# A change to a kernel

A Trainium2 kernel in raw Bass. Each change is traced through the code before it is run; then its result is given, and at the end why.

## The inputs

The reference program's inputs, by name, type and shape:

~~~text
x: float32 [512, 512]
src: int32 [8192]
dst: int32 [8192]
edge_attr_8: float32 [8192, 8]
L0_gnn_Wq: float32 [512, 512]
L0_gnn_bq: float32 [512]
L0_gnn_Wk: float32 [512, 512]
L0_gnn_bk: float32 [512]
L0_gnn_Wv: float32 [512, 512]
L0_gnn_bv: float32 [512]
L0_gnn_Wo: float32 [512, 512]
L0_gnn_bo: float32 [512]
L0_gnn_ln1_g: float32 [512]
L0_gnn_ln1_b: float32 [512]
L0_gnn_ln2_g: float32 [512]
L0_gnn_ln2_b: float32 [512]
L0_gnn_W1: float32 [512, 1024]
L0_gnn_b1: float32 [1024]
L0_gnn_W2: float32 [1024, 512]
L0_gnn_b2: float32 [512]
L1_gnn_W_l: float32 [512, 512]
L1_gnn_b_l: float32 [512]
L1_gnn_W_r: float32 [512, 512]
L1_gnn_gamma: float32 [512]
L1_gnn_beta: float32 [512]
L2_gnn_W1: float32 [512, 1024]
L2_gnn_b1: float32 [1024]
L2_gnn_W2: float32 [1024, 512]
L2_gnn_b2: float32 [512]
L3_gnn_eps: float32 []
L3_gnn_W1: float32 [512, 512]
L3_gnn_b1: float32 [512]
L3_gnn_W2: float32 [512, 512]
L3_gnn_b2: float32 [512]
L3_gnn_gamma: float32 [512]
L3_gnn_beta: float32 [512]
~~~

## The kernel

This version passes the check below. Parts that the changes do not touch are left out, as marked.

~~~python
from collections import namedtuple
from contextlib import ExitStack
import concourse.bass as bass
from concourse import mybir
ALU = mybir.AluOpType
ACT = mybir.ActivationFunctionType
AX = mybir.AxisListType
F32 = mybir.dt.float32
F32R = mybir.dt.float32r
BF16 = mybir.dt.bfloat16
F16 = mybir.dt.float16
I32 = mybir.dt.int32
U16 = mybir.dt.uint16
P = 128
N = 512
D = 512
F = 1024
H = 8
HP = H // 2
DH = D // H
E = 8192
NT = N // P
FT = F // P
ET = E // P
BW = 14
NBK = -(-N // BW)
KW = H + 1
BROWS = BW * KW
# ... lines 29 to 35 stand in the diff
RING = 2
ACC = 4
STAGES = 3
FIXED = SLOTS - GROUP
MAX_TRIPS = -(-(ET * NBK - FIXED) // GROUP)
FLOOR = -3e38
ENDS, PICK, NEEDS = 130, 200, 400
# ... lines 43 to 45 left out
UNITS = NT * H // 2
HELD = 8
W_SHIFT = 60.0
TINY = 1e-37
COLS = {}
for _name, _tiles in (("bq", NT), ("bk", NT), ("ln1_g", NT), ("ln1_b", NT), ("ln2_g", NT), ("ln2_b", NT),
                      ("b1_0", FT), ("b_l", NT), ("gamma1", NT), ("beta1", NT), ("b1_2", FT), ("b1_3", NT)):
    COLS[_name] = (sum(t for _, t in COLS.values()), _tiles)
N_COLS = sum(t for _, t in COLS.values())
ROWS = ("bv", "bo", "b2_0", "b2_2", "b2_3", "gamma3", "beta3")
Place = namedtuple("Place", ("full", "rounded"))
def gnn_kernel(nc, x, src, dst, bias, eps, cols, rows, wq, wk, wv, wo, w1_0, w2_0,
               wl_t, wr_t, w1_2, w2_2, w1_3t, w2_3t, out):
    ctx = ExitStack()
    with ctx:
        def sb(name, shape, dt=F32):
            return ctx.enter_context(nc.sbuf_tensor(name, shape, dt))
        def sb_rounded(name, shape):
            at = nc.sbuf_base
            assert at % 32 == 0
# ... lines 66 to 70 left out
        ident = sb("ident", [P, P])
# ... lines 72 to 74 left out
        t_sb, t_sb_r = sb_rounded("t_sb", [P, NT, N])
        q_t, q_t_r = sb_rounded("q_t", [P, NT, N])
        k_t, k_t_r = sb_rounded("k_t", [P, NT, N])
        v_sb, v_sb_r = sb_rounded("v_sb", [P, NT, H, DH + 1])
        c1, c1_r = sb_rounded("c1", [P, NT, N])
        wide, wide_r = sb_rounded("wide", [P, FT, N])
        big, big_r = sb_rounded("big", [P, NT * KW, N])
# ... lines 82 to 84 left out
        bmax = sb("bmax", [P, H])
        bmax_all = sb("bmax_all", [P, H])
        iota_f = sb("iota_f", [P, N])
        ident_b = sb("ident_b", [P, P], BF16)
        before = sb("before", [P, P])
        loop_i = sb("loop_i", [P, P])
        ones = sb("ones", [P, P])
        picked = sb("picked", [P, 2, SLOTS])
        slot1 = sb("slot1", [P, SLOTS])
# ... lines 94 to 100 left out
        rows_u = sb("rows_u", [1, SLOTS], U16)
# ... lines 102 to 108 left out
        low_col = sb("low_col", [P, NT, H])
# ... lines 110 to 122 left out
        rcnt_sb = sb("rcnt_sb", [P, N])
        steps = rcnt_sb[:, 0:1 + SLOTS]
# ... lines 125 to 128 left out
        for name, words in (("mask", SLOTS * BW), ("bias", HP * P), ("src", P), ("dst", P), ("low", P),
                            ("hot", SLOTS), ("pick", 2 * SLOTS), ("order", 2 * ET)):
            cuts[name] = late[:, at:at + words]
            at += words
        mask = cuts["mask"].bitcast(BF16).rearrange("p (s a w) -> p s a w", a=2, w=BW)
# ... lines 134 to 142 left out
        low_f = z_flat[0:ET, 256:256 + NBK + 1]
# ... lines 144 to 148 left out
        stage = z_sb[:, 0:STAGES, :]
        wp = wslot_r[:, 3, :, :].rearrange("p t n -> p (t n)")[:, 0:SLOTS * 2 * KW].rearrange(
            "p (s a k) -> p s a k", a=2, k=KW)
        st_ring = c1_r[:, :, :].rearrange("p t n -> p (t n)")[:, 0:RING * GROUP * 2 * BROWS].rearrange(
            "p (g a w k) -> p g a w k", g=RING, w=BW, k=KW)
        hot_ring = wide_r[:, 0:RING * GROUP, :].rearrange("p (g s) n -> p g s n", g=RING)
        c2 = wslot[:, 0, :, :]
        by_head = big[:, :, :].rearrange("p (t k) n -> p t k n", k=KW)
        counts = by_head[:, :, H, :]
        warm = ident_b[:, :].unsqueeze(1).broadcast_to([P, N // P, P])
        no_edge = t_sb
        q_hi, q_lo, k_lo = x_sb_r, q_t_r, k_t_r
        k_hi = wslot_r[:, 0, :, :]
        held_e = wide
# ... lines 163 to 169 left out
        LAST_BANKS = (3, 0, 1, 2)
# ... lines 171 to 183 left out
        def colp(name, t):
            a, _ = COLS[name]
# ... lines 186 to 188 left out
        acc = ctx.enter_context(nc.psum_tensor("acc", [P, ACC * N], F32))
        bank = [acc[:, i * N:(i + 1) * N] for i in range(ACC)]
        bank += [ctx.enter_context(nc.psum_tensor(f"bank{i}", [P, N], F32)) for i in range(ACC, 8)]
        S = {name: sem(name) for name in (
# ... lines 193 to 202 left out
            "picks_ready", "rows_ready", "picks_mm", "weights_mm", "weights_read", "round_steps", "built", "pair_mm", "pair_steps",
            "evacuated", "staged", "b_out0", "b_out1", "b_out2", "c2_in", "qkv_mm",
            "qkv_ready",
            "c1_ready", "no_edge_ready", "bv_in", "b_ready", "qk_steps", "st_mm", "lows_found", "e_ready", "e_turned",
            "p_ready", "pv_mm", "x_again", "att_ready", "wo_mm", "ff1_mm",
            "ff1_ready", "ff2_mm", "deg_mm", "deg_diag", "deg_parts", "deg_std", "third_added", "loop_steps", "c2_turned", "c2_ready",
# ... lines 209 to 211 left out
        parts, made = {}, {"hi_scalar": 0, "lo_vector": 0}
        for name, tiles in (("att", NT), ("ff_in", NT), ("ff_mid", FT), ("h1", NT), ("h1_t", NT), ("mean", NT), ("y", NT),
                            ("gcn_in", NT), ("gcn_mid", FT), ("gcn_out", NT), ("h3", NT), ("gin_in", NT),
                            ("gin_mid", NT)):
            hi_by, lo_by = "scalar", "vector"
            hi_by, lo_by = "hi_" + hi_by, "lo_" + lo_by
# ... lines 218 to 232 stand in the diff
            return 16 * sum(len(block_parts(i)) for i in range(k, b, STAGES))
        block = ctx.enter_context(nc.Block())
        @block.sync
        def _(sp):
            for t in range(NT):
                sp.dma_start(x_sb[:, t, :], x[t * P:(t + 1) * P, :]).then_inc(S[f"x_in{t}"], 16)
# ... lines 239 to 242 left out
            for b in range(NBK):
                sp.wait_ge(S["staged"], b + 1)
                for (t, nodes), first, n in block_parts(b):
                    sp.dma_start(by_head[nodes, t, :, :],
                                 stage[first * KW:(first + n) * KW, b % STAGES, :]
                                 ).then_inc(S[f"b_out{b % STAGES}"], 16)
            for k in range(STAGES):
                sp.wait_ge(S[f"b_out{k}"], blocks_out(k, NBK))
            sp.sem_inc(S["b_ready"], 1)
            sp.wait_ge(S["weights_read"], 2)
# ... lines 253 to 257 left out
            sp.dma_start(c2, counts).then_inc(S["c2_in"], 16)
# ... lines 259 to 262 left out
            def load(name, matrix, half=None):
                to = weights[name][0].full
                if half is not None:
                    to = to[:, half * NT:(half + 1) * NT, :]
                elif matrix.shape[1] == F:
                    to = to.rearrange("p (k a) n -> p k (a n)", a=2)
                sp.dma_start(to, k_major(matrix)).then_inc(S[name + "_in"], 16)
# ... lines 270 to 286 left out
        def _(pool):
            nc.gpsimd.iota(steps[:, :], [[1, 1 + SLOTS]], base=0, channel_multiplier=0,
                           allow_small_or_imprecise_dtypes=True).then_inc(S["tables"], 1)
            nc.gpsimd.memset(ident[:, :], 0.0).then_inc(S["pool_order"], 1)
            nc.gpsimd.memset(ones[:, :], 1.0).then_inc(S["pool_order"], 1)
            pool.wait_ge(S["pool_order"], 2)
            nc.gpsimd.affine_select(out=ident[:, :], in_=ident[:, :], compare_op=ALU.not_equal, fill=1.0,
# ... lines 294 to 300 stand in the diff
            nc.gpsimd.memset(pick, 0.0).then_inc(S["pick_zeros"], 1)
            nc.gpsimd.memset(wp[:, :, 0, H:].bitcast(F32), 1.0).then_inc(S["tables"], 1)
            nc.gpsimd.memset(wp[:, :, 1, H:].bitcast(F32), 0.0).then_inc(S["tables"], 1)
            pool.wait_ge(S["lows_ready"], 1)
# ... lines 305 to 313 stand in the diff
            act.dma_start(idx_dst, dst.rearrange("(t p) -> t p", p=P)).then_inc(S["dst_in"], 16)
            act.dma_start(att_b, bias).then_inc(S["bias_in"], 16)
            act.dma_start(idx_src, src.rearrange("(t p) -> t p", p=P)).then_inc(S["src_in"], 16)
            act.dma_start(col[:, :], cols).then_inc(S["cols_in"], 16)
            act.dma_start(gin_c[:, :], eps.rearrange("(a b) -> a b", a=1).partition_broadcast(P)
                          ).then_inc(S["eps_in"], 16)
# ... lines 320 to 323 left out
            def twice(name, t, whole, hi, source, function, done, between=None, **kw):
                nc.scalar.activation(hi.rounded[:, t, :], source, function, **kw).then_inc(S[parts[name][0]], 1)
                if between:
                    between()
                nc.scalar.activation(whole.full[:, t, :], source, function, **kw).then_inc(S[done], 1)
# ... lines 329 to 336 left out
            def ln_relu(n, to, done):
                for t in range(NT):
                    ln_std(n, t)
                    act.wait_ge(S["ln_coef"], n * NT + t + 1)
                    nc.scalar.activation(to[:, t, :], x_sb[:, t, :], ACT.Relu, bias=shift[:, t:t + 1],
                                         scale=rstd[:, t:t + 1]).then_inc(S[done], 1)
            def weight_hi(name, q):
                part = slice(q * FT // 4, (q + 1) * FT // 4)
                lo, hi = weights[name]
                nc.scalar.copy(hi.rounded[:, part, :], lo.full[:, part, :]).then_inc(S[name + "_hi"], 1)
            def to_t(done, banks, to=t_sb, gain=None, offset=None):
                for t in range(NT):
# ... lines 349 to 352 left out
                    nc.scalar.activation(to[:, t, :], bank[banks + t][:, :], ACT.Identity, **kw
                                         ).then_inc(S["t_ready"], 1)
            act.wait_ge(S["eps_column"], 1)
            act.sem_inc(S["evacuated"], 2)
# ... lines 357 to 386 left out
            for q in range(2):
                from_pe = bank[6 + q][:, 0:4 * SLOTS].rearrange("p (h s) -> p s h", h=4)
                nc.scalar.copy(wp[:, 0:SLOTS, 0, 4 * q:4 * q + 4], from_pe).then_inc(S["w_hi"], 1)
# ... lines 390 to 399 left out
            def clear(b):
                nc.scalar.copy(bank[b][0:BROWS, :], zero_c[0:BROWS, :].broadcast_to([BROWS, N])
# ... lines 402 to 410 left out
            for b in range(NBK):
                if b % 8 == 0:
                    _, pairs_end = nc.values_load_multi_w_load_instructions(
                        ends_u[0:1, b:min(b + 8, NBK + 3)], engines=[mybir.EngineType.Activation])
                a = bank[(b + 1) % ACC][0:BROWS, :]
                act.wait_ge(S["pair_mm"], pairs_end[b % 8])
                if b >= STAGES:
                    act.wait_ge(S[f"b_out{b % STAGES}"], blocks_out(b % STAGES, b))
                nc.scalar.copy(stage[0:BROWS, b % STAGES, :], a).then_inc(S["staged"], 1)
                act.wait_ge(S["staged"], b + 1)
                if b >= NBK - ACC:
                    act.sem_inc(S["evacuated"], 1)
                else:
                    nc.scalar.copy(a, zero_c[0:BROWS, :].broadcast_to([BROWS, N])).then_inc(S["evacuated"], 1)
# ... lines 425 to 438 stand in the diff
                    act.wait_ge(S["lows_found"], i + 1)
                    nc.scalar.activation(e, e, ACT.Exp, bias=low_col[:, n // 4, h:h + 1], scale=-1.0
                                         ).then_inc(S["e_ready"], 1)
            def hi_part(name, t, hi, source, function=ACT.Copy, **kw):
                nc.scalar.activation(hi.rounded[:, t, :], source, function, **kw).then_inc(S[parts[name][0]], 1)
            act.wait_ge(S["wo_in"], 16)
            for t in range(NT):
                nc.scalar.copy(c1_hi.rounded[:, t, :], t_lo.full[:, t, :]).then_inc(S["wo_hi"], 1)
# ... lines 447 to 524 left out
        def _(dve):
# ... lines 526 to 535 left out
            def split_lo(name, t, whole, hi, lo=None, ready=None):
                hi_by, before_hi, lo_by, _ = parts[name]
# ... lines 538 to 540 left out
                to = whole if lo is None else lo
                nc.vector.tensor_tensor(to.rounded[:, t, :], whole.full[:, t, :], hi.rounded[:, t, :].bitcast(F32),
                                        ALU.subtract).then_inc(S[lo_by], 1)
            def rest_of(name, t, source, hi, lo, scale=None):
                hi_by, before_hi, lo_by, _ = parts[name]
                dve.wait_ge(S[hi_by], before_hi + t + 1)
                if scale is None:
                    ins = nc.vector.tensor_tensor(lo.rounded[:, t, :], source, hi.rounded[:, t, :].bitcast(F32),
                                                  ALU.subtract)
                else:
                    ins = nc.vector.scalar_tensor_tensor(out=lo.rounded[:, t, :], in0=source, scalar=scale,
# ... lines 552 to 554 left out
            def weight_hi(name, q):
                part = slice(q * FT // 4, (q + 1) * FT // 4)
                lo, hi = weights[name]
                nc.vector.tensor_copy(hi.rounded[:, part, :], lo.full[:, part, :]).then_inc(S[name + "_hi"], 1)
            def weight_lo(name, q, after):
                part = slice(q * FT // 4, (q + 1) * FT // 4)
# ... lines 561 to 564 left out
            def moments(t, source, done):
                link(nc.vector.bn_stats(stats[:, t, :], source[:, t, :]))
                nc.vector.bn_aggr(mv[:, t, :], stats[:, t, :]).then_inc(S[done], 1)
            def ln_coef(n, t, divided=False):
                c = slice(t, t + 1)
# ... lines 570 to 575 left out
            def ln_plain(n, t, source):
                dve.wait_ge(S["ln_coef"], n * NT + t + 1)
                nc.vector.tensor_scalar(z_sb[:, t, :], source[:, t, :], rstd[:, t:t + 1], shift[:, t:t + 1],
# ... lines 579 to 585 left out
            mark(nc.vector.tensor_copy(slot1[:, :], steps[:, 1:1 + SLOTS]))
            mark(nc.vector.tensor_single_scalar(high_f, low_f[:, 0:NBK], float(BW - 1), ALU.add))
# ... lines 588 to 591 left out
            link(nc.vector.tensor_scalar(meets_lo, low_f[:, 0:NBK], tops[:, 0:1], None, ALU.is_le))
# ... lines 593 to 595 left out
            nc.vector.tensor_tensor(upto, before[0:ET, 0:ET], ident[0:ET, 0:ET], ALU.add
                                    ).then_inc(S["meets_ready"], 1)
            mark(nc.vector.tensor_copy(ident_b[:, :], ident[:, :]))
# ... lines 599 to 631 left out
            def slot_table(r, base, c):
                step(base + 1, nc.vector.tensor_scalar(inside[:, c], slot1[0:NBK, c], ends[:, 0:1], None, ALU.is_gt))
# ... lines 634 to 636 left out
            def slot_picks(r, base, c):
                def column(first):
                    return slice(first + c.start, first + c.stop)
                dve.wait_ge(S["slots_mm"], r + 1)
                for a in range(2):
                    half = slice(a * ET, (a + 1) * ET)
                    last = nc.vector.tensor_tensor(pick2[half, a, c], bank[4][half, column(PICK)], slot1[half, c],
                                                   ALU.is_equal)
                last.then_inc(S["picks_ready"], 1)
                nc.vector.tensor_single_scalar(rows_u[:, c], bank[4][0:1, column(NEEDS)], float(NBK + 1),
                                               ALU.add).then_inc(S["rows_ready"], 1)
            def slot_masks(c):
                n = c.stop - c.start
                return nc.vector.tensor_tensor(
                    mask[:, c, :, :], steps[:, 1:1 + BW].unsqueeze(1).unsqueeze(1).broadcast_to([P, n, 2, BW]),
                    picked[:, 1, c].unsqueeze(2).unsqueeze(3).broadcast_to([P, n, 2, BW]), ALU.is_equal)
            def slot_weights(count, c):
                dve.wait_ge(S["w_hi"], 2)
                for q in range(2):
                    from_pe = bank[6 + q][:, 0:4 * SLOTS].rearrange("p (h s) -> p s h", h=4)[:, c, :]
# ... lines 657 to 659 left out
            def chunk_weights(count):
                from_pe = chunk_w.rearrange("p (h s) -> p s h", h=H)
                step(count + 1, nc.vector.tensor_copy(wp[:, chunk, 0, 0:H], from_pe))
                step(count + 2, nc.vector.tensor_tensor(wp[:, chunk, 1, 0:H], from_pe,
                                                        wp[:, chunk, 0, 0:H].bitcast(F32), ALU.subtract))
            whole, early = slice(0, SLOTS), slice(0, RING * GROUP)
            later, chunk = slice(RING * GROUP, SLOTS), slice(FIXED, SLOTS)
            next_masks, last_masks = slice(RING * GROUP, 6 * GROUP), slice(6 * GROUP, SLOTS)
            def slot_columns(r, base, c):
                dve.wait_ge(S["picks_mm"], r + 1)
                step(base + 2, nc.vector.tensor_copy(
                    picked[:, :, c], bank[5][:, 0:2 * SLOTS].rearrange("p (a s) -> p a s", a=2)[:, :, c]))
            def one_hots(u, s0, ks=range(GROUP), freed=None):
                for k in ks:
                    if freed is not None:
# ... lines 675 to 677 left out
            def left_sides(u, s0):
                c = slice(s0, s0 + GROUP)
                nc.vector.tensor_tensor(
                    st_ring[:, u, :, :, :],
                    mask[:, c, :, :].rearrange("p s a w -> p (s a) w").unsqueeze(3).broadcast_to(
                        [P, 2 * GROUP, BW, KW]),
                    wp[:, c, :, :].bitcast(F32).rearrange("p s a k -> p (s a) k").unsqueeze(2).broadcast_to(
                        [P, 2 * GROUP, BW, KW]), ALU.mult).then_inc(S["built"], 1)
# ... lines 686 to 688 left out
            def qkv_out(n):
                t = n % NT
                dve.wait_ge(S["qkv_mm"], n + 1)
                if n < 2 * NT:
                    b = colp("bq" if n < NT else "bk", t)
                    hi, lo = (q_hi, q_lo) if n < NT else (k_hi, k_lo)
                    nc.vector.tensor_scalar(hi[:, t, :], bank[4 + t][:, :], b, None, ALU.add).then_inc(S["qk_steps"], 1)
                    dve.wait_ge(S["qk_steps"], n + 1)
                    ins = nc.vector.scalar_tensor_tensor(out=lo[:, t, :], in0=bank[4 + t][:, :], scalar=b,
                                                         in1=hi[:, t, :].bitcast(F32), op0=ALU.add,
                                                         op1=ALU.subtract)
                else:
                    ins = nc.vector.tensor_tensor(v_sb[:, t, :, 0:DH],
                                                  bank[4 + t][:, :].rearrange("p (h d) -> p h d", h=H),
                                                  rowp("bv").rearrange("p (h d) -> p h d", h=H), ALU.add)
                ins.then_inc(S["qkv_ready"], 1)
# ... lines 705 to 728 left out
            dve.sem_inc(S["weights_read"], 1)
            build(1, 1, GROUP)
            step(8, slot_masks(next_masks))
            link(nc.vector.tensor_scalar(rounds_f[:, :], ends_row[:, NBK - 1:NBK], float(GROUP - 1 - FIXED),
                                         float(GROUP), ALU.add, ALU.max))
            link(nc.vector.tensor_copy(pairs_i[:, :], rounds_f[:, :]))
            mark(nc.vector.tensor_single_scalar(rounds_i[:, :], pairs_i[:, :], GROUP.bit_length() - 1,
# ... lines 736 to 738 left out
            dve.wait_ge(S["cols_in"], 16)
            dve.wait_ge(S["bv_in"], 16)
            settle()
            dve.wait_ge(S["ends_ready"], 1)
            trips = dve.value_load(rounds_i[0:1, 0:1], min_val=1, max_val=MAX_TRIPS)
            for g in range(RING, NG - 1):
# ... lines 745 to 751 stand in the diff
            with nc.vector.Fori(0, trips) as j:
                build(NG - 1, 0, FIXED, j * GROUP + (FIXED - RING * GROUP))
                at = j * 6 + 9
                dve.wait_ge(S["built"], j + NG)
                step(at + 1, nc.vector.tensor_single_scalar(slot1[:, chunk], slot1[:, chunk], float(GROUP), ALU.add))
                slot_table(j + 1, at + 1, chunk)
                slot_picks(j + 1, at + 1, chunk)
                slot_columns(j + 1, at + 1, chunk)
                step(at + 4, slot_masks(chunk), False)
# ... lines 761 to 770 stand in the diff
                m = n // 4
                dve.wait_ge(S["st_mm"], n + 1)
                dve.wait_ge(S["no_edge_ready"], m + 1)
                for a in range(2):
                    i, h = 2 * n + a, 2 * (n % 4) + a
# ... lines 776 to 786 stand in the diff
                    p = by_head[:, :, h, m * P:(m + 1) * P]
                    nc.vector.tensor_tensor(p, bank[4 + a][:, :].rearrange("p (t j) -> p t j", t=NT), p, ALU.mult
                                            ).then_inc(S["p_ready"], 1)
            def normalise(j):
                m, half = j // 2, j % 2
                dve.wait_ge(S["pv_mm"], j + 1)
# ... lines 793 to 799 left out
            def on_diagonal(to, column):
                nc.vector.tensor_tensor(to.rearrange("p (t c) -> p t c", t=NT),
                                        ident[:, :].unsqueeze(1).broadcast_to([P, NT, P]),
                                        column[:, :].unsqueeze(2).broadcast_to([P, NT, P]), ALU.mult
                                        ).then_inc(S["deg_diag"], 1)
            def wo_lo(t):
                dve.wait_ge(S["wo_hi"], t + 1)
                nc.vector.tensor_tensor(t_lo.rounded[:, t, :], t_lo.full[:, t, :],
# ... lines 808 to 814 stand in the diff
                weigh(n)
                if n < 3:
                    edges_out(n + 1)
                if n >= 2 and n % 2 == 0:
                    normalise(n // 2 - 1)
                if n in (5, 7, 9, 11):
                    t = n // 2 - 2
                    nc.vector.tensor_reduce(deg[:, t:t + 1], counts[:, t, :], AX.X, ALU.add
# ... lines 823 to 871 left out
            for t in range(NT):
                link(nc.vector.tensor_copy(c1_hi.rounded[:, t, :], c1[:, t, :]))
                nc.vector.tensor_tensor(c1_lo.rounded[:, t, :], c1[:, t, :], c1_hi.rounded[:, t, :].bitcast(F32),
# ... lines 875 to 896 left out
            for t in range(NT):
                d = slice(t * P, (t + 1) * P)
                mark(nc.vector.tensor_tensor(c1[:, t, d], c1[:, t, d], ident[:, :], ALU.add))
            settle()
            for t in range(NT):
                d = slice(t * P, (t + 1) * P)
                mark(nc.vector.tensor_copy(c1_hi.rounded[:, t, d], c1[:, t, d]))
            settle()
            for t in range(NT):
                d = slice(t * P, (t + 1) * P)
                nc.vector.tensor_tensor(c1_lo.rounded[:, t, d], c1[:, t, d], c1_hi.rounded[:, t, d].bitcast(F32),
# ... lines 908 to 911 left out
            def bn_coefs(t):
                c = slice(t, t + 1)
# ... lines 914 to 926 left out
            def add_column(c):
                dve.wait_ge(S["back_mm"], c + 1)
                d = slice(c * P, (c + 1) * P)
# ... lines 930 to 933 left out
            def add_last(t):
                dve.wait_ge(S["back_mm"], NT + t)
                d = slice(D - P, D)
# ... lines 937 to 982 left out
            link(nc.vector.tensor_scalar(loop_i[:, :], ident[:, :], gin_c[:, 0:1], None, ALU.mult))
            dve.wait_ge(S["c2_in"], 16)
            for t in range(NT):
                d = slice(t * P, (t + 1) * P)
# ... lines 987 to 1025 left out
            for t in range(NT):
                c = slice(t, t + 1)
# ... lines 1028 to 1039 left out
        def _(pe):
            def tile(ap, t):
                return ap[:, t * P:(t + 1) * P]
            def turn(source, first, done):
                for c in range(NT):
                    for t in range(NT):
                        last = nc.tensor.transpose(tile(bank[first + c], t), tile(source[:, t, :], c), ident[:, :])
                    last.then_inc(S[done], 1)
            def turn_by_row(source, first, ready, base, done, between=None):
                for t in range(NT):
                    if between and t == NT // 2:
                        between()
                    pe.wait_ge(S[ready], base + t + 1)
                    for c in range(NT):
                        last = nc.tensor.transpose(tile(bank[first + c], t), tile(source[:, t, :], c), ident[:, :])
                        if t == NT - 1:
                            last.then_inc(S[done], 1)
# ... lines 1057 to 1061 left out
            def product_by_row(banks, lhs, rhs, ready, done):
                terms = list(zip(lhs, rhs))
                for n, (a, r) in enumerate(terms):
                    pe.wait_ge(*ready[n][0])
                    for i in range(2):
                        for m, b in enumerate(banks):
                            nc.tensor.matmul(bank[b][:, :], tile(a[0], m), r[i], start=(n == 0 and i == 0), stop=False)
                for m, b in enumerate(banks):
                    for n, (a, r) in enumerate(terms):
                        if m == 0:
                            pe.wait_ge(*ready[n][1])
                        last = nc.tensor.matmul(bank[b][:, :], tile(a[1], m), r[0], start=False,
                                                stop=(n == len(terms) - 1))
                    last.then_inc(S[done], 1)
            def product_in_parts(banks, lhs, rhs, ready, done, group=1, weight_lo=None, second=None, started=False,
                                 by_tile=0, free={}):
                terms = list(zip(lhs, rhs))
                def highs(m):
                    if second and m == NT:
                        pe.wait_ge(*second)
                    for k, (a, r) in enumerate(terms):
# ... lines 1083 to 1086 left out
                for k, (a, r) in enumerate(terms if by_tile else ()):
# ... lines 1088 to 1094 left out
                for m, b in enumerate(banks):
# ... lines 1096 to 1099 left out
                    for k, (a, r) in enumerate(terms):
# ... lines 1101 to 1103 left out
                        last = nc.tensor.matmul(bank[b][:, :], tile(a[1], m), r[0], start=False,
                                                stop=(k == len(terms) - 1))
                    last.then_inc(S[done], 1)
            def keep_warm(b, n):
                for _ in range(n):
                    nc.tensor.matmul(bank[b][:, :].rearrange("p (a n) -> p a n", a=N // P), ident_b[:, :], warm, start=True, stop=True)
# ... lines 1110 to 1115 left out
            def product(banks, lhs, rhs, done, ready=None, base=0):
                for m, b in enumerate(banks):
                    for k, (a, r) in enumerate(zip(lhs, rhs)):
                        if ready and m == 0:
                            pe.wait_ge(S[ready], base + k + 1)
                        last = nc.tensor.matmul(bank[b][:, :], tile(a, m), r, start=(k == 0),
                                                stop=(k == len(lhs) - 1))
                    last.then_inc(S[done], 1)
            def ks(a, n=NT):
# ... lines 1125 to 1128 left out
            nc.tensor.matmul(bank[5][0:NBK, 0:P], low_f[0:1, 0:NBK], ones[0:1, :], start=True, stop=True
                             ).then_inc(S["lows_mm"], 1)
            nc.tensor.matmul(bank[4][0:NBK, 0:ET], meets, upto, start=True, stop=True)
            nc.tensor.matmul(bank[4][0:NBK, ET:2 * ET], meets, ident[0:ET, 0:ET], start=True, stop=True)
# ... lines 1133 to 1140 left out
            def bias_turned():
                pe.wait_ge(S["bias_top"], 1)
                nc.tensor.transpose(bank[6][0:HP, 0:P], bmax[:, 0:HP], ident[:, :]).then_inc(S["bias_turned"], 1)
            def bias_spread():
                pe.wait_ge(S["bias_column"], 1)
                for a in range(2):
                    last = nc.tensor.matmul(bank[6][a * ET:(a + 1) * ET, P:P + HP],
# ... lines 1148 to 1178 stand in the diff
            qkv += [(bank[4 + t], tile(wslot[:, 1, k, :], t), t_sb[:, k, :], k) for t in range(NT) for k in range(NT)]
            qkv += [(bank[4 + t], tile(t_sb[:, k, :], t), wslot[:, 2, k, :], k) for t in range(NT) for k in range(NT)]
            def qkv_step(n):
                to, left, right, k = qkv[n]
                if n % (NT * NT) == 0:
                    pe.wait_ge(S[("wq_in", "wk_in", "wv_in")[n // (NT * NT)]], 16)
                if k == 0 and n >= NT * NT:
                    pe.wait_ge(S["qkv_ready"], n // NT - NT + 1)
                ins = nc.tensor.matmul(to[:, :], left, right, start=(k == 0), stop=(k == NT - 1))
                if k == NT - 1:
                    ins.then_inc(S["qkv_mm"], 1)
            def choices(s0, n=GROUP):
                _, held = nc.values_load_multi_w_load_instructions(
# ... lines 1192 to 1200 stand in the diff
                        last = nc.tensor.matmul(to, st_ring[:, u, 2 * k + a, :, :].rearrange("p w k -> p (w k)"),
                                                hot_ring[:, u, k, :], start=False, stop=False, skip_group_check=True)
                    last.then_inc(S["pair_mm"], 1)
            def zeros(banks):
                for b in banks:
                    last = nc.tensor.matmul(bank[b].rearrange("p (a n) -> p a n", n=P),
                                            zero_b[:, 0:1].broadcast_to([P, P]), warm, start=True, stop=True)
                return last
            bias_turned()
# ... lines 1210 to 1216 stand in the diff
            keep_warm(3, 8)
            pe.wait_ge(S["round_steps"], 2)
            for i, t in enumerate((0, 2, 1, 3)):
                pe.wait_ge(*((S["z_ready"], t + 1) if t < 2 else (S["z_scalar"], t - 1)))
                for c in range(NT):
                    last = nc.tensor.transpose(tile(bank[Z_BANKS[c]], t), tile(z_sb[:, t, :], c), ident[:, :])
                    if i == NT - 1:
                        last.then_inc(S["turned"], 1)
            for g in range(NG - 1):
                pairs(g, g % RING, held[GROUP * (g % 2):GROUP * (g % 2 + 1)])
                if g == 0:
                    pe.wait_ge(S["t_ready"], NT)
                if g == 1:
                    pe.wait_ge(S["weights_read"], 1)
                for n, after in enumerate(qkv_group):
                    if after == g:
                        qkv_step(n)
                if g % 2 == 1 and g < NG - 2:
                    held = choices((g + 1) * GROUP, 2 * GROUP)
                if g == 2:
                    pe.wait_ge(S["ends_ready"], 1)
                    trips = pe.value_load(rounds_i[0:1, 0:1], min_val=1, max_val=MAX_TRIPS)
# ... lines 1239 to 1247 stand in the diff
                    pe.wait_ge(S["lows_found"], 2 * n - 2)
# ... lines 1249 to 1263 stand in the diff
                        last = nc.tensor.transpose(tile(bank[4 + a], t), tile(held_e[:, i % HELD, :], t), ident[:, :])
                    last.then_inc(S["e_turned"], 1)
            def weighted(n):
# ... lines 1267 to 1272 stand in the diff
                for a in range(2):
                    h = 2 * (n % 4) + a
                    o = bank[6 + half][:, (h % 4) * (DH + 1):(h % 4 + 1) * (DH + 1)]
                    for t in range(NT):
                        last = nc.tensor.matmul(o, by_head[:, t, h, m * P:(m + 1) * P], v_sb[:, t, h, :],
                                                start=(t == 0), stop=(t == NT - 1))
# ... lines 1279 to 1301 stand in the diff
                    weighted(n - 1)
            pe.wait_ge(S["lows_found"], 2 * UNITS)
            for t in range(NT):
                pe.wait_ge(S["att_ready"], 2 * NT - 1 if t == NT - 1 else 2 * t + 2)
                for c in range(NT):
                    if t == NT - 1 and c == NT // 2:
                        pe.wait_ge(S["att_ready"], 2 * NT)
                    last = nc.tensor.transpose(tile(bank[c], t), tile(z_sb[:, t, :], c), ident[:, :])
                    if t == NT - 1:
                        last.then_inc(S["turned"], 1)
# ... lines 1312 to 1337 left out
            for k in range(NT):
                pe.wait_ge(*reads("h1")[k][1])
                for m in range(NT):
                    last = nc.tensor.matmul(bank[m][:, :], tile(h1[k][1], m), c1s[k][0], start=False,
                                            stop=(k == NT - 1))
                    if k == NT - 1:
                        last.then_inc(S["agg1_mm"], 1)
# ... lines 1345 to 1347 left out
            def lin_part(m, left, right, ready, first, done=None):
                to = bank[4 + m][:, :]
                for k in range(NT):
                    if ready:
                        pe.wait_ge(*ready[k][0])
                    nc.tensor.matmul(to, tile(left[k][0], m), right[k][0], start=(first and k == 0), stop=False)
                for k in range(NT):
                    if ready:
                        pe.wait_ge(*ready[k][1])
                    nc.tensor.matmul(to, tile(left[k][0], m), right[k][1], start=False, stop=False)
                    last = nc.tensor.matmul(to, tile(left[k][1], m), right[k][0], start=False,
                                            stop=(not first and k == NT - 1))
                if done:
                    last.then_inc(S[done], 1)
            def back(t):
                pe.wait_ge(S["bn_ready"], t + 1)
                for c in range(NT):
                    if t == c == NT - 1:
                        pe.wait_ge(S["third_added"], 1)
                    to = tile(bank[t], c) if t < NT - 1 else bank[LAST_BANKS[c]][:, 0:P]
                    last = nc.tensor.transpose(to, tile(bn_t[:, t, :], c), ident[:, :])
                    if t == NT - 1 or c == NT - 1:
                        last.then_inc(S["back_mm"], 1)
# ... lines 1371 to 1397 left out
                nc.tensor.matmul(bank[b][:, :], one_row, b2_rows[1], start=False, stop=False)
            product_in_parts(lo, halves(wide_at, wide_lo), w_3[NT:], reads("gin_mid"), "gin2_mm", started=True)
def kernel(**inputs):
    import numpy as np
    import concourse.bacc as bacc
    from concourse.bass_utils import run_bass_kernel_spmd
# ... lines 1404 to 1411 stand in the diff
        "cols": as_cols(g["L0_gnn_bq"], g["L0_gnn_bk"], g["L0_gnn_ln1_g"], g["L0_gnn_ln1_b"], g["L0_gnn_ln2_g"],
                        g["L0_gnn_ln2_b"], g["L0_gnn_b1"], g["L1_gnn_b_l"], g["L1_gnn_gamma"], g["L1_gnn_beta"],
                        g["L2_gnn_b1"], g["L3_gnn_b1"]),
        "rows": np.stack([g["L0_gnn_bv"], g["L0_gnn_bo"], g["L0_gnn_b2"], g["L2_gnn_b2"], g["L3_gnn_b2"],
                          g["L3_gnn_gamma"], g["L3_gnn_beta"]]),
        "wq": g["L0_gnn_Wq"], "wk": g["L0_gnn_Wk"], "wv": g["L0_gnn_Wv"], "wo": g["L0_gnn_Wo"],
# ... lines 1418 to 1424 left out
    for name, a in arrays.items():
        a = np.ascontiguousarray(a)
        feeds["in_" + name] = a
        args.append(nc.dram_tensor("in_" + name, a.shape, mybir.dt.from_np(a.dtype), kind="ExternalInput").ap())
    args.append(nc.dram_tensor("out_x", (N, D), F32, kind="ExternalOutput").ap())
    gnn_kernel(nc, *args)
    r = run_bass_kernel_spmd(nc, [feeds], core_ids=[0])
    return r.results[0]["out_x"][np.argsort(node_at)]
~~~

## The check

Each version is built for the chip and then run in the instruction-level simulator with its race detector on. The run must end, and the outputs must be finite and agree with the reference within bounds. A version can fail by a data race, a semaphore race, a deadlock, NaN or inf, wrong values, a read of memory that it has not written, or a refusal by the build. The simulator fills memory that was never written with NaN and refuses most reads of bytes that still belong to an earlier tile. The race detector takes semaphore waits and drains, with what follows from them, as order. Queue order serves between TensorE's matmuls and transposes, except in the row-tile case below; on another engine it does not order a compute instruction's write after an earlier compute instruction's read, whatever the distance. It also counts as data races, when nothing orders them, two engines on one PSUM bank and 32-partition quadrant, reads included; two matmuls from different row tiles of one tiling mode into one bank and quadrant; and two Pool instructions in which different Q7 cores both read or both write the same 16 partitions, the cores being counted from each operand's start partition. A wait on an engine's compute instruction covers its earlier compute instructions. Most reads of SBUF or PSUM bytes last written under another tensor's name are refused, padding included.

## Change 1, to the kernel above

~~~diff
--- before.py
+++ after.py
@@ -29,7 +29,8 @@
 BLOCKS = P // BW
 TAKEN = BLOCKS * BW
 LEFT = P - TAKEN
-assert NT * TAKEN + NT * LEFT == N and LEFT * NT <= BW and NBK == NT * BLOCKS + 1
+FIRST = NT * LEFT
+assert NT * TAKEN + FIRST == N and FIRST <= BW and NBK == NT * BLOCKS + 1
 SLOTS = 100
 GROUP = 4
 NG = SLOTS // GROUP
@@ -218,15 +219,15 @@
             parts[name] = (hi_by, made[hi_by], lo_by, made[lo_by])
             made[hi_by] += tiles
             made[lo_by] += tiles
-        qkv_group = [g for g, steps in enumerate([7, 4, 3] + [2] * 13 + [0, 2, 0, 2, 0, 2, 0] + [2]) for _ in range(steps)]
+        qkv_group = [g for g, steps in enumerate([7, 4, 3] + [2] * 13 + [0, 2, 0, 2, 2, 2]) for _ in range(steps)]
         Z_BANKS = (3, 0, 4, 5)
-        LAST_V = range(3 * NT - 2, 3 * NT)
-        assert qkv_group[NT * LAST_V[0] - 1] + RING < NG - 1
+        LAST_V = 3 * NT - 2
+        assert len(qkv_group) == 3 * NT * NT and qkv_group[-1] + RING < NG - 1
         chunk_w = bank[4][:, 0:H * GROUP]
         def block_parts(n):
-            b = NBK - 1 - n
-            if b == NBK - 1:
-                return [((t, slice(TAKEN, P)), t * LEFT, LEFT) for t in range(NT)]
+            b = NBK - 2 - n
+            if b < 0:
+                return [((t, slice(TAKEN, P)), BW - FIRST + t * LEFT, LEFT) for t in range(NT)]
             first = b % BLOCKS
             return [((b // BLOCKS, slice(first, first + (BW - 1) * BLOCKS + 1, BLOCKS)), 0, BW)]
         def blocks_out(k, b):
@@ -294,7 +295,7 @@
                                     base=0, pattern=[[-1, P]], channel_multiplier=1).then_inc(S["consts"], 1)
             nc.gpsimd.affine_select(out=before[:, :], in_=ones[:, :], compare_op=ALU.is_gt, fill=0.0,
                                     base=0, pattern=[[1, P]], channel_multiplier=-1).then_inc(S["consts"], 1)
-            nc.gpsimd.iota(low_f, [[-BW, NBK + 1]], base=(NBK - 1) * BW, channel_multiplier=0,
+            nc.gpsimd.iota(low_f, [[-BW, NBK + 1]], base=FIRST + (NBK - 2) * BW, channel_multiplier=0,
                            allow_small_or_imprecise_dtypes=True).then_inc(S["tables"], 2)
             nc.gpsimd.iota(need_c[:, :], [[0, 1]], base=-NBK, channel_multiplier=1,
                            allow_small_or_imprecise_dtypes=True).then_inc(S["tables"], 1)
@@ -305,9 +306,9 @@
             node_of = iota_f[:, :].rearrange("p (t c) -> p t c", t=NT)
             for t in range(NT):
                 nc.gpsimd.iota(node_of[:, t, 0:TAKEN].rearrange("p (i j) -> p i j", j=BLOCKS),
-                               [[1, BW], [BW, BLOCKS]], base=t * TAKEN, channel_multiplier=0,
+                               [[1, BW], [BW, BLOCKS]], base=FIRST + t * TAKEN, channel_multiplier=0,
                                allow_small_or_imprecise_dtypes=True).then_inc(S["tables"], 1)
-            nc.gpsimd.iota(node_of[:, :, TAKEN:], [[LEFT, NT], [1, LEFT]], base=NT * TAKEN, channel_multiplier=0,
+            nc.gpsimd.iota(node_of[:, :, TAKEN:], [[LEFT, NT], [1, LEFT]], base=0, channel_multiplier=0,
                            allow_small_or_imprecise_dtypes=True).then_inc(S["tables"], 1)
         @block.scalar
         def _(act):
@@ -425,14 +426,12 @@
             nc.scalar.activation(std[:, 0:1], zero_c[:, :], ACT.Exp).then_inc(S["scalar_order"], 1)
             def counts_out(t):
                 act.wait_ge(S["c2_turned"], t + 1)
-                nc.scalar.copy(c1[:, t, :], bank[4 + t][:, :]).then_inc(S["c1_ready"], 1)
-            counts_out(1)
+                nc.scalar.copy(c1[:, t, :], bank[6 + t % 2][:, :]).then_inc(S["c1_ready"], 1)
             act.wait_ge(S["no_edge_ready"], 1)
             counts_out(0)
             for n in range(UNITS):
-                if n == 1:
-                    counts_out(2)
-                    counts_out(3)
+                if 1 <= n < NT:
+                    counts_out(n)
                 for a in range(2):
                     i, h = 2 * n + a, 2 * (n % 4) + a
                     e = held_e[:, i % HELD, :]
@@ -745,7 +744,7 @@
                 build(g, g % RING, g * GROUP, (g - RING) * GROUP)
                 if g == RING + 1:
                     step(9, slot_masks(last_masks))
-                for n in range(LAST_V[0]):
+                for n in range(3 * NT):
                     if qkv_group[(n + 1) * NT - 1] + RING == g:
                         qkv_out(n)
             settle()
@@ -761,10 +760,9 @@
                 dve.wait_ge(S["weights_mm"], j + 2)
                 chunk_weights(at + 4)
             dve.sem_inc(S["weights_read"], 1)
-            qkv_out(LAST_V[0])
             def edges_out(m):
-                source = bank[4][:, :] if m == 0 else c1[:, m, :]
-                dve.wait_ge(*((S["c2_turned"], 1) if m == 0 else (S["c1_ready"], 2 if m == 1 else m + 1)))
+                source = bank[6][:, :] if m == 0 else c1[:, m, :]
+                dve.wait_ge(*((S["c2_turned"], 1) if m == 0 else (S["c1_ready"], m + 1)))
                 nc.vector.tensor_scalar(no_edge[:, m, :], source, 0.0, NO_EDGE, ALU.is_equal, ALU.mult
                                         ).then_inc(S["no_edge_ready"], 1)
             def lowest(n):
@@ -776,11 +774,13 @@
                     if i >= HELD:
                         dve.wait_ge(S["e_turned"], i - HELD + 1)
                     nc.vector.tensor_tensor_reduce(
-                        out=held_e[:, i % HELD, :], in0=bank[2 * (n % 2) + a][:, :], in1=no_edge[:, m, :],
+                        out=held_e[:, i % HELD, :], in0=bank[2 * ((n + 1) % 2) + a][:, :], in1=no_edge[:, m, :],
                         scale=-DH ** -0.5, scalar=HIGHEST, op0=ALU.add, op1=ALU.min,
                         accum_out=low_col[:, m, h:h + 1]).then_inc(S["lows_found"], 1)
             def weigh(n):
                 m = n // 4
+                if n == 0:
+                    dve.wait_ge(S["b_ready"], 1)
                 for a in range(2):
                     h = 2 * (n % 4) + a
                     dve.wait_ge(S["e_turned"], 2 * n + a + 1)
@@ -808,7 +808,6 @@
                                         c1_hi.rounded[:, t, :].bitcast(F32), ALU.subtract).then_inc(S["wo_lo"], 1)
             edges_out(0)
             lowest(0)
-            qkv_out(LAST_V[1])
             for n in range(UNITS):
                 if n + 1 < UNITS:
                     lowest(n + 1)
@@ -1148,31 +1147,30 @@
                                             top_c[:, a:a + 1].broadcast_to([HP, ET]), ident[0:HP, 0:HP],
                                             start=True, stop=True)
                 last.then_inc(S["bias_spread"], 1)
-            def pair_table(r, c):
+            def slot_choice(r, c):
                 def column(first):
                     return slice(first + c.start, first + c.stop)
                 pe.wait_ge(S["slots_ready"], r + 1)
-                pe.sem_inc(S["pair_steps"], 1)
                 nc.tensor.matmul(bank[4][:, column(PICK)], order_f,
                                  slot_hot[:, c], start=True, stop=True)
                 nc.tensor.matmul(bank[4][0:1, column(NEEDS)], need_c[:, :], slot_hot[:, c], start=True, stop=True
                                  ).then_inc(S["slots_mm"], 1)
+            def slot_nodes(r, c):
+                def column(first):
+                    return slice(first + c.start, first + c.stop)
                 pe.wait_ge(S["picks_ready"], r + 1)
                 nc.tensor.matmul(bank[5][:, column(0)], src_f, pick[0:ET, c], start=True, stop=True)
                 nc.tensor.matmul(bank[5][:, column(SLOTS)], dst_f, pick[0:ET, c], start=True, stop=False)
                 nc.tensor.matmul(bank[5][:, column(SLOTS)], low_b, slot_hot[:, c], start=False, stop=True
                                  ).then_inc(S["picks_mm"], 1)
+            def slot_bias(c, first):
                 pe.wait_ge(S["weights_exp"], HP)
-                if type(r) is not int:
-                    pe.wait_ge(S["rows_ready"], r + 1)
                 for h in range(HP):
-                    if type(r) is int:
+                    if first:
                         to = bank[6 + h // 2][:, h % 2 * 2 * SLOTS:(h % 2 + 1) * 2 * SLOTS].rearrange(
                             "p (a s) -> p a s", a=2)[:, :, c]
                     else:
                         to = chunk_w[:, h * 2 * GROUP:(h + 1) * 2 * GROUP].rearrange("p (a s) -> p a s", a=2)
-                        nc.tensor.matmul(bank[4][:, P:].rearrange("p (a n) -> p a n", n=P), ident_b[:, :],
-                                         warm[:, 1:, :], start=True, stop=True)
                     last = nc.tensor.matmul(to, att_b[:, h, :], pick2[:, :, c], start=True, stop=True)
                 last.then_inc(S["weights_mm"], 1)
             qkv = [(bank[4 + t], tile(wslot[:, 0, k, :], t), t_sb[:, k, :], k) for t in range(NT) for k in range(NT)]
@@ -1192,9 +1190,10 @@
                     rows_u[0:1, s0:s0 + n], engines=[mybir.EngineType.PE], min_val=1, max_val=NBK + 1,
                     skip_runtime_bounds_check_because="a block's number plus one, made on the chip from a table")
                 return held
-            def pairs(g, u, held):
-                pe.wait_ge(S["built"], g + 1)
-                for k in range(GROUP):
+            def pairs(g, u, held, ks=range(GROUP)):
+                if ks[0] == 0:
+                    pe.wait_ge(S["built"], g + 1)
+                for k in ks:
                     pe.wait_ge(S["evacuated"], held[k])
                     to = acc[0:BROWS, bass.ds((held[k] & (ACC - 1)) * N, N)]
                     for a in range(2):
@@ -1210,7 +1209,10 @@
             bias_spread()
             pe.wait_ge(S["tables"], 6)
             pe.wait_ge(S["lows_ready"], 1)
-            pair_table(0, slice(0, SLOTS))
+            pe.sem_inc(S["pair_steps"], 1)
+            slot_choice(0, slice(0, SLOTS))
+            slot_nodes(0, slice(0, SLOTS))
+            slot_bias(slice(0, SLOTS), True)
             zeros((1, 2)).then_inc(S["pair_mm"], 1)
             pe.wait_ge(S["rows_ready"], 1)
             held = choices(0, 2 * GROUP)
@@ -1239,9 +1241,15 @@
             with nc.tensor.Fori(0, trips) as j:
                 pe.wait_ge(S["rows_ready"], j + 1)
                 pe.sem_inc(S["pair_steps"], 1)
-                pairs(j + (NG - 1), 0, choices(FIXED))
-                pe.wait_ge(S["qkv_ready"], LAST_V[0])
-                pair_table(j + 1, slice(FIXED, SLOTS))
+                held = choices(FIXED)
+                again = slice(FIXED, SLOTS)
+                pairs(j + (NG - 1), 0, held, (0,))
+                pe.wait_ge(S["qkv_ready"], LAST_V)
+                slot_choice(j + 1, again)
+                pairs(j + (NG - 1), 0, held, (1, 2))
+                slot_nodes(j + 1, again)
+                pairs(j + (NG - 1), 0, held, (3,))
+                slot_bias(again, False)
             def scores(n):
                 m, k = n // 4, n % 4
                 if n >= 2:
@@ -1249,15 +1257,13 @@
                 for i, (left, right) in enumerate(((q_hi, k_hi), (q_hi, k_lo), (q_lo, k_hi))):
                     for a in range(2):
                         r = slice(a * DH, (a + 1) * DH)
-                        last = nc.tensor.matmul(bank[2 * (n % 2) + a][:, :], left[r, k, m * P:(m + 1) * P],
+                        last = nc.tensor.matmul(bank[2 * ((n + 1) % 2) + a][:, :], left[r, k, m * P:(m + 1) * P],
                                                 right[r, k, :], start=(i == 0), stop=(i == 2))
                 last.then_inc(S["st_mm"], 1)
             def e_turn(n):
                 for a in range(2):
                     i = 2 * n + a
                     pe.wait_ge(S["e_ready"], i + 1)
-                    if i == 0:
-                        pe.wait_ge(S["c1_ready"], 2)
                     if i >= 2:
                         pe.wait_ge(S["p_ready"], i - 1)
                     for t in range(NT):
@@ -1267,6 +1273,8 @@
                 m, half = n // 4, n % 4 // 2
                 pe.wait_ge(S["p_ready"], 2 * n + 2)
                 if n == 0:
+                    pe.wait_ge(S["c1_ready"], 3)
+                if n == 2:
                     pe.wait_ge(S["c1_ready"], NT)
                 if n >= 4 and n % 2 == 0:
                     pe.wait_ge(S["att_ready"], n // 2 - 1)
@@ -1279,23 +1287,29 @@
                 if n % 2 == 1:
                     last.then_inc(S["pv_mm"], 1)
             pe.wait_ge(S["staged"], NBK)
+            for k in range(STAGES):
+                pe.wait_ge(S[f"b_out{k}"], blocks_out(k, NBK - 1))
+            dense = stage[0:BROWS, (NBK - 1) % STAGES, :]
+            dense_counts = ident[0:BROWS, (BW - FIRST) * KW + H:BROWS:KW].rearrange("p (t i) -> p t i", t=NT)
             def counts_turn(c):
+                to = bank[6 + c % 2]
                 for t in range(NT):
-                    last = nc.tensor.transpose(tile(bank[4 + c], t), tile(counts[:, t, :], c), ident[:, :])
-                last.then_inc(S["c2_turned"], 1)
+                    nc.tensor.transpose(to[:, t * P:t * P + TAKEN], tile(counts[0:TAKEN, t, :], c),
+                                        ident[0:TAKEN, 0:TAKEN])
+                nc.tensor.matmul(to.rearrange("p (t n) -> p t n", t=NT)[:, :, TAKEN:], tile(dense, c), dense_counts,
+                                 start=True, stop=True).then_inc(S["c2_turned"], 1)
+            pe.wait_ge(S["qkv_ready"], 3 * NT)
+            counts_turn(0)
             scores(0)
-            pe.wait_ge(S["b_ready"], 1)
-            pe.wait_ge(S["weights_read"], 2)
-            counts_turn(0)
             scores(1)
             counts_turn(1)
+            pe.wait_ge(S["weights_read"], 2)
             for n in range(UNITS + 1):
                 if n < UNITS:
                     e_turn(n)
-                if n == 0:
-                    pe.wait_ge(S["qkv_ready"], 3 * NT)
-                    counts_turn(2)
-                    counts_turn(3)
+                if n < 2:
+                    pe.wait_ge(S["c1_ready"], n + 1)
+                    counts_turn(n + 2)
                 if n + 2 < UNITS:
                     scores(n + 2)
                 if n >= 1:
@@ -1404,8 +1418,8 @@
     def as_cols(*vectors):
         return np.ascontiguousarray(np.concatenate([np.asarray(v).reshape(-1, P) for v in vectors]).T)
     g = {k: np.asarray(v) for k, v in inputs.items()}
-    taken = np.arange(NT * TAKEN).reshape(NT, BLOCKS, BW).transpose(0, 2, 1).reshape(NT, TAKEN)
-    node_at = np.concatenate([taken, np.arange(NT * TAKEN, N).reshape(NT, LEFT)], axis=1).reshape(N)
+    taken = np.arange(FIRST, N).reshape(NT, BLOCKS, BW).transpose(0, 2, 1).reshape(NT, TAKEN)
+    node_at = np.concatenate([taken, np.arange(FIRST).reshape(NT, LEFT)], axis=1).reshape(N)
     arrays = {
         "x": g["x"][node_at], "src": g["src"], "dst": g["dst"], "edge_bias": np.transpose(g["edge_attr_8"].reshape(ET, P, HP, 2), (3, 0, 2, 1)).reshape(2 * ET, HP, P),
         "gin_eps": g["L3_gnn_eps"].reshape(1),
~~~

### Trace

1. Hunks, with BLOCKS=9, TAKEN=126, LEFT=2, NBK=37, NG=25, FIXED=96, BROWS=126.
- Constants: `FIRST`=8.
- `qkv_group` tail, `LAST_V`=10, `block_parts` order (the short block comes last).
- Pool iotas: new bases for `low_f` and `node_of`.
- ScalarE `counts_out`: reads bank 6+t%2, in order 0 to 3.
- VectorE: all twelve `qkv_out` run in the fixed groups. `edges_out(0)` reads bank 6, `lowest` swaps bank pairs, `weigh(0)` waits on `b_ready`.
- TensorE: `pair_table` is split in three. A `pair_steps` increment, a `rows_ready` wait and a filler matmul on bank 4 go.
- `pairs` is split by `ks` and interleaved in the `Fori`.
- `scores` banks, `c1_ready` waits, new `counts_turn` on banks 6/7, `b_out` waits on TensorE.
- Host: `node_at`.

2. Asserts. 4·126+8=512, 8≤14, 37=4·9+1. The `qkv_group` length is 7+4+3+26+8=48. The last entry is g=21, and 23<24. The asserts hold.

3. Is every `qkv_out` emitted? Steps 40–41 fall in g=17, 42–43 in g=19, 44–45 in g=20, 46–47 in g=21. So `qkv_out(10)` comes at g=21 and `qkv_out(11)` at g=23, both inside `range(2, 24)`. Step 44 waits for `qkv_ready`≥8, which `qkv_out(7)` gives at g=13. `qkv_ready` reaches 12 before the VectorE loop.

4. Do the node numbers agree? `low_f[n]` = 8+35·14−14n, giving 498 at n=0, 8 at n=35, −6 at n=36. `block_parts(n)` has b=35−n, whose first node by `taken` is 8+14b: 498 at n=0, 8 at n=35. Block 36 spans −6..7, so node 0 sits at row 6, and `BW - FIRST + t*LEFT` gives 6, 8, 10, 12. `node_of` and `node_at` use the same bases. The consumers of a negative `low_f` are partly left out.

5. The loop, trip j=0. `rounds_f` is at least GROUP, so `trips`≥1 and this trip always runs. The TensorE sequence is:
- wait `rows_ready`≥1, `choices(96)`;
- pair 0, after `built`≥25 and `evacuated`;
- wait `qkv_ready`≥10, `slots_ready`≥2;
- `slot_choice` writes bank 4 columns 296..299 and `[0:1]` 496..499, `slots_mm`→2;
- pairs 1 and 2;
- wait `picks_ready`≥2, `slot_nodes` writes bank 5;
- pair 3;
- `slot_bias` writes `chunk_w` = `bank[4][:, 0:32]`, all four quadrants.

Is `slot_choice` clear of earlier readers? Banks 4 and 5 were last read by `qkv_out(8)` and `qkv_out(9)`, which `qkv_ready`≥10 covers. On trip j≥1 `chunk_weights` of trip j−1 precedes `left_sides` of trip j on VectorE, so `built`≥j+25 covers it.

6. Is `slot_bias` clear of `slot_picks`? VectorE reads bank 4 three times there. Two `tensor_tensor` reads end with `last.then_inc(S["picks_ready"], 1)`. After them comes `tensor_single_scalar(rows_u[:, c], bank[4][0:1, column(NEEDS)], ...)`, which increments `rows_ready`.

The removed lines were `if type(r) is not int: pe.wait_ge(S["rows_ready"], r + 1)`, placed just before the `chunk_w` matmuls. Between `slot_choice` and `slot_bias`, TensorE now passes these waits:
- `evacuated`≥`held[1..3]`. ScalarE raises it after waits on `pair_mm`, `b_out` and `staged`, none of which follows the `rows_u` instruction of this trip.
- `picks_ready`≥2. It covers the second `tensor_tensor` and earlier instructions, not the later read.
- `weights_exp`≥4, met long before.

The wait `rows_ready`≥2 comes only at the top of trip 1, after the write. The columns differ (496..499 against 0..31), but the Trainium skill, "PSUM — Partial Sum Buffer", states that two engines collide on one bank and quadrant even at disjoint columns. Dropping the filler matmul removed the byte overlap, not the bank conflict. The VectorE read of bank 4, quadrant 0, and the TensorE write to it are unordered on every trip.

7. The first table, r=0. `slot_bias(..., True)` writes banks 6 and 7, so the same read of bank 4 does not meet it.

8. `pair_steps` goes from two increments per trip to one, and the first increment now precedes the `slots_ready` wait. No printed line waits on it; any waiter is in lines left out.

9. Can the loop deadlock? VectorE gives `built` j+25, `slots_ready` j+2, waits `slots_mm` j+2, gives `picks_ready`, waits `picks_mm` j+2, then `weights_mm` j+2. TensorE supplies these in the same order. The `evacuated` waits need `pair_mm` counts of earlier pairs, whose order is unchanged. The printed waits form no cycle.

10. The new `b_out` waits. `blocks_out(k, 36)` = 16·12 = 192 for each k. Block 36 adds four DMAs to `b_out0`, up to 256. Could these fill the count of 192 early? ScalarE stages block 36 only after `b_out0`≥`blocks_out(0, 36)`=192, and the queue issues those DMAs after `staged`≥37. The value 192 therefore means blocks 0..33 of that stage.

11. `counts_turn` operands. The transposes read `counts[0:126, t, :]`, written by the DMAs of blocks 0..35. The block-36 DMAs write partitions 126..127, outside that read. The input is 126×128, the output 128×126, the identity 126×126. `dense` = `stage[0:126, 0, :]` is covered by `staged`≥37. The `dense_counts` columns are 62, 71, …, 125: eight values, row·9+8 for rows 6..13, arranged 4×2 like the output `[:, :, 126:]`. The final `start=True` clears bits, not the transposed data. All 512 columns are written.

12. Banks 6 and 7.
- `counts_turn(0)` and `(1)` follow `qkv_ready`≥12.
- Bank 6 is read by `edges_out(0)`, then by `counts_out(0)` after `no_edge_ready`≥1.
- `counts_turn(2)` waits `c1_ready`≥1, and `counts_turn(3)` waits ≥2.
- `weighted(0)` writes bank 6 after `c1_ready`≥3, and `weighted(2)` writes bank 7 after ≥4.
Each reuse has its wait.

13. Progress of the attention part. `counts_out(1)` needs `c2_turned`≥2, given before `e_turn(0)`. `counts_out(2)` needs 3, given at n=0, and ScalarE reaches it after `lows_found`≥4, so `weighted(0)` proceeds. `edges_out(3)` needs `c1_ready`≥4, which follows the Exp at `lows_found`≥6 and `c2_turned`≥4 from n=1. This chain resolves.

14. `scores` and `lowest` both use bank 2·((n+1)%2)+a: banks 2/3 at n=0, 0/1 at n=1, 0/1 at n=15. `staged`≥37 covers the ScalarE reads of the accumulator banks. `e_turn` on banks 4/5 follows `weights_read`≥2; with its `c1_ready` wait gone, nothing of the counts lives in those banks now. `weigh(0)` touches all 128 partitions of `by_head` after `b_ready`.

15. Weighing. The layout, the counts path and the attention waits close. Step 8 rests on unseen lines and leaves a small chance of a hang. The fault of step 6 depends only on printed lines, lies in loop trip 0, which always runs, and comes before all the changed attention code. The forecast is that the detector reports a PSUM bank conflict between the `chunk_w` matmul in `slot_bias` and the `rows_u` read of bank 4.

Verdict before the run: it fails with a data race (chance of passing: 10 in 100).

### Result

The version failed with a data race.

~~~text
PsumBankConflict: PSUM bank conflict (core 0): PE WRITE(bank4) and the earlier DVE READ(bank4) both use PSUM bank 4, partitions 0-31, and nothing orders them: the earlier instruction is DVE instruction #209 and engine PE is only synchronized with DVE instructions through #208.
Prior Instruction I-1261 : DVE TensorScalarPtr out=[dt.uint16@rows_u_set+96:[[100, 1], [1, 4]]] in=[dt.float32@bank4_set+496:[[512, 1], [1, 4]], 38] op0=AluOpType.add reverse0=False op1=AluOpType.bypass reverse1=False apply_transpose=False is_tensor_scalar_addr=False is_scalar_tensor_tensor=False is_tensor_tensor_scan=False negate_second_output=False  update:S[rows_ready]++1
Current Instruction I-3633 :  PE Matmult wait:S[weights_exp]>=4 out=[dt.float32@bank4_set:[[512, 128], [1, 8]]] in=[dt.float32@row_bc_set+3004:[[3584, 128], [100, 2], [1, 4]], dt.float32@row_bc_set+1912:[[3584, 128], [1, 128]]] start_tensor_calc=True stop_tensor_calc=True tile_size=(128, 128) tile_position=(0, 0) 
~~~

## Trying a fix

Step 6 found this fault. I-1261 is the `rows_u` read of bank 4 at column 496, counted by `rows_ready`; I-3633 is the first `chunk_w` matmul of `slot_bias`. TensorE is covered only through DVE #208, the `picks_ready` instruction, and the read is #209.

~~~diff
--- before.py
+++ after.py
@@ -1250,4 +1250,5 @@
                 slot_nodes(j + 1, again)
                 pairs(j + (NG - 1), 0, held, (3,))
+                pe.wait_ge(S["rows_ready"], j + 2)
                 slot_bias(again, False)
             def scores(n):
~~~

The wait for `rows_ready` at j + 2 orders each trip's `rows_u` read before the `chunk_w` writes to bank 4. VectorE gives that count right after `picks_ready`, before it waits for `picks_mm` or `weights_mm`, so no cycle arises. The filler matmul stays out. The remaining risk is a second fault hidden behind this one: the changed `pair_steps` count, whose waiters, if any, are not printed, or the attention part's bank order. Chance of passing: 77 in 100.

The patched version passed the check.

The run confirms the cause in the simulator; the patched version was not run on a chip. The wait on `rows_ready` at `j + 2` cures the fault. It gives up only the overlap of the `chunk_w` matmuls with the `rows_u` read, and the split of `pair_table` stays. The `pair_steps` count and the attention hunks passed together with it, and none was tested alone. No second place to mend shows in the printed lines.

## Why change 1 failed

The deciding rule, in the message and in the Trainium skill, "PSUM — Partial Sum Buffer", is that two engines must not use one bank and 32-partition quadrant without order, even at different addresses. Before the change, `if type(r) is not int: pe.wait_ge(S["rows_ready"], r + 1)` protected these lines.

On a chip, by that page, such an overlap raises `PSUM_COLLISION` (status 1004), and the colliding read can return wrong values, here into `rows_u`.

The trace in hindsight. Step 6 holds and decided it: it listed the waits between `slot_choice` and `slot_bias` and applied the bank and quadrant rule to disjoint columns.

Step 4 (users of a negative `low_f`) and step 8 (waiters on `pair_steps`) rested on left-out lines. The patched version keeps both changes, and those of steps 10 to 14, so these doubts are settled for the simulator's check, not for the chip.

To carry over. When a TensorE helper is split and its waits are redistributed, list every VectorE or ScalarE access to each PSUM bank it writes, and check that a wait covers the last of them, not the one before. Disjoint columns in one bank and quadrant still need that wait.
